# A change to a kernel

A Trainium2 kernel in raw Bass. Each change is traced through the code before it is run; then its result is given, and at the end why.

## The inputs

From the reference program:

~~~python
kernel_name = 'mk_xattn_ffn_d1_seqx_r8_9e84fe'
~~~

The reference program's inputs, by name, type and shape:

~~~text
x: float32 [4, 256, 256]
ctx_1024: float32 [4, 256, 128]
L0_xattn_Wq: float32 [256, 2048]
L0_xattn_Wk: float32 [128, 2048]
L0_xattn_Wv: float32 [128, 2048]
L0_xattn_Wo: float32 [2048, 256]
L0_xattn_gq: float32 [128]
L0_xattn_gk: float32 [128]
L0_ffn_W_fc: float32 [1024, 256]
L0_ffn_W_proj: float32 [256, 1024]
~~~

## The kernel

This version passes the check below. Parts that the changes do not touch are left out, as marked.

~~~python
import math
import concourse.bass as bass
from concourse import mybir
from contextlib import ExitStack
def xattn_ffn(nc, x, ctx, Wq, Wk, Wv, Wo, gq, gk, W_fc, W_proj, out):
    f32 = mybir.dt.float32
    f32r = mybir.dt.float32r
    bf16 = mybir.dt.bfloat16
    ALU = mybir.AluOpType
    ACT = mybir.ActivationFunctionType
    AX = mybir.AxisListType
    P = 128
    B, SQ, DIM = x.shape
    SKV, CD = ctx.shape[1:]
    D = gq.shape[0]
    H = Wq.shape[1] // D
    HID = W_fc.shape[0]
    GROUP = 64
    NT = B * SQ // P
    KC = DIM // P
    HT = HID // P
    HALF = B * SQ // 2
    QT = SQ // P
    KT = SKV // P
    T4 = HALF // P
    PAIRS = H // 2
    STEPS = B * PAIRS
    UT = 2 * KT
    NG = 2 * KC * HID // GROUP
    CHUNKS = 16
    CG = NG // CHUNKS
    EPS = 1e-5
    EPS_F = 2.0 ** -23
    CLIP = 1.00117176771164e-08
# ... lines 35 to 39 left out
    with es:
        def sb(name, shape, dt=f32):
            return es.enter_context(nc.sbuf_tensor(name, shape, dt))
        def sem(name):
            return es.enter_context(nc.semaphore(name))
        xt = sb("xt", [P, NT, DIM])
        ct = sb("ct", [P, NT, CD])
        Wqr = [sb(f"Wqr{i}", [P, KC, 2 * D]) for i in range(2)]
# ... lines 48 to 102 left out
        def kept(place, n):
            part = place[:, n * KC * 2 * D:(n + 1) * KC * 2 * D]
            return part.rearrange("p (c n) -> p c n", c=KC)
# ... lines 106 to 108 left out
        Wqh = [kept(place, n) for place, n in homes]
        Wql = [kept(place, n + 1) for place, n in homes]
# ... lines 111 to 119 left out
        def bank(name):
            return es.enter_context(nc.psum_tensor(name, [P, 512], f32))
# ... lines 122 to 129 left out
        s_g = sem("s_g")
        s_wq = [sem("s_wq0"), sem("s_wq1")]
        s_wk = [sem("s_wk0"), sem("s_wk1")]
        s_wv = sem("s_wv")
# ... lines 134 to 137 left out
        s_const = sem("s_const")
        s_gg = sem("s_gg")
        s_st = sem("s_st")
        s_mv = sem("s_mv")
# ... lines 142 to 165 left out
        wT_dve = sem("wT_dve")
        wqh_done = sem("wqh_done")
        wql_done = sem("wql_done")
        wkh_done = sem("wkh_done")
        wkl_done = sem("wkl_done")
# ... lines 171 to 186 left out
        exp_done = [sem("exp_done0"), sem("exp_done1")]
        rec_done = [sem("rec_done0"), sem("rec_done1")]
        pn_done = [sem("pn_done0"), sem("pn_done1")]
        pt_done = [sem("pt_done0"), sem("pt_done1")]
        pth_done = [sem("pth_done0"), sem("pth_done1")]
        ptl_done = [sem("ptl_done0"), sem("ptl_done1")]
        av_done = [sem("av_done0"), sem("av_done1")]
        oh_done = [sem("oh_done0"), sem("oh_done1")]
        ol_done = [sem("ol_done0"), sem("ol_done1")]
        y_done = sem("y_done")
        x1_done = sem("x1_done")
        s_table = sem("s_table")
        ssek0_done = sem("ssek0_done")
        rk0_done = sem("rk0_done")
        f1_done = sem("f1_done")
        hr_done = sem("hr_done")
        hs_done = sem("hs_done")
        sh_done = sem("sh_done")
        sl_done = sem("sl_done")
        h4_done = sem("h4_done")
        ha_done = sem("ha_done")
        f2_done = sem("f2_done")
        fs_done = sem("fs_done")
        fv_done = sem("fv_done")
        fr_done = sem("fr_done")
        yo_done = sem("yo_done")
        WARM = 26
# ... lines 214 to 219 left out
        X_CALLS = [(0, bT[0]), (1, bB), (2, bB), (3, bB), (0, bB), (1, bB), (2, bB), (3, bT[1])]
        X_AT = {4: 2, 6: 3, 7: 4, 12: 5, 20: 6, 28: 7}
        C_TILES = [slice(0, KT), slice(KT, KT + 4), slice(KT + 4, NT)]
        def pair(n):
            return 0 <= n < STEPS
        T_AT = {5: 0, 6: 1, 7: 2, 10: 3, 11: 4, 12: 5, 13: 6, 14: 7, 15: 8, 18: 9, 19: 10, 20: 11, 21: 12, 22: 13, 23: 14, 26: 15}
        block = es.enter_context(nc.Block())
        @block.sync
        def _(sp):
            def load_k(n):
                if n >= 2:
                    sp.wait_ge(wkl_done, n - 1)
                p = 2 * D * n
                sp.dma_start(Wkr[n % 2][:, :], Wk[:, p:p + 2 * D]).then_inc(s_wk[n % 2], 16)
            def load_q(n):
                if n >= 2:
                    sp.wait_ge(wql_done, n - 1)
                p = 2 * D * n
                sp.dma_start(Wqr[n % 2][:, :, :],
                             Wq.rearrange("(c p) n -> p c n", p=P)[:, :, p:p + 2 * D]).then_inc(s_wq[n % 2], 16)
            def load_wo(m):
                hs_ = slice(m * H // 2, (m + 1) * H // 2)
                sp.dma_start(Wor[:, hs_, :], Wo.rearrange("(h p) n -> p h n", p=P)[:, hs_, :]).then_inc(s_wo[m], 16)
            sp.dma_start(xt[:, 0:QT, :], x_v[:, 0:QT, :]).then_inc(s_x[0], 16)
            load_k(0)
            sp.dma_start(ct[:, 0:KT, :], ctx_v[:, 0:KT, :]).then_inc(s_c[0], 16)
            load_q(0)
            sp.dma_start(ct[:, KT:NT, :], ctx_v[:, KT:NT, :]).then_inc(s_c[1], 16)
            load_k(1)
            load_q(1)
            sp.dma_start(Wvr[:, :, :], Wv.rearrange("p (h d) -> p h d", d=D)).then_inc(s_wv, 16)
            load_wo(0)
            load_k(2)
            load_q(2)
            load_wo(1)
            sp.dma_start(xt[:, QT:NT, :], x_v[:, QT:NT, :]).then_inc(s_x[1], 16)
            load_k(3)
            load_q(3)
            for n in range(4, PAIRS):
                load_k(n)
                load_q(n)
            sp.wait_ge(ww_done, PAIRS)
            sp.dma_start(fpr[0].rearrange(flat3).rearrange("p (j d) -> p j d", j=HT),
                         W_fc.rearrange("(j p) d -> p j d", p=P)).then_inc(s_ffn[0], 16)
            sp.dma_start(fpr[1].rearrange(flat3).rearrange("p (t h) -> p t h", t=KC),
                         W_proj.rearrange("(t p) h -> p t h", p=P)).then_inc(s_ffn[1], 16)
            for n in range(NT // 2):
                sp.wait_ge(yo_done, n + 1)
                sp.dma_start(out_v[:, 2 * n:2 * n + 2, :], yo[:, 2 * n:2 * n + 2, :]).then_inc(s_out, 16)
            sp.wait_ge(s_out, 16 * NT // 2)
        @block.gpsimd
        def _(gp):
# ... lines 272 to 279 left out
            def ln_rstd(call, b, rows=1):
                s = slice(b * QT, (b + rows) * QT)
                gp.wait_ge(s_lnv, call)
                gp.tensor_tensor(rstd[:, s], lnv[:, s], mhalf[:, 0:QT * rows], ALU.pow).then_inc(s_rstd, 1)
            def ln_norm(b, call):
                gp.wait_ge(s_rstd, call)
                for t in range(b * QT, (b + 1) * QT):
                    last = gp.tensor_scalar(xn[:, t, :], xt[:, t, :], mv[:, t, 0:1], rstd[:, t:t + 1],
                                            ALU.subtract, ALU.mult)
                last.then_inc(s_xn, 1)
            def split_k_hi(n):
                gp.wait_ge(s_wk[n % 2], 16 * (n // 2 + 1))
                gp.tensor_scalar(Wkh[:, n, :], Wkr[n % 2][:, :], 1.0, 1.0, ALU.mult, ALU.mult).then_inc(wkh_done, 1)
            def split_k_lo(n):
                gp.wait_ge(wkh_done, n + 1)
                gp.tensor_tensor(Wkl[:, n, :], Wkr[n % 2][:, :], Wkh[:, n, :].bitcast(f32),
                                 ALU.subtract).then_inc(wkl_done, 1)
            def split_q_hi(n):
                gp.wait_ge(s_wq[n % 2], 16 * (n // 2 + 1))
                gp.tensor_scalar(Wqh[n], Wqr[n % 2][:, :, :], 1.0, 1.0, ALU.mult, ALU.mult).then_inc(wqh_done, 1)
            def split_q_lo(n):
                gp.wait_ge(wqh_done, n + 1)
                gp.tensor_tensor(Wql[n], Wqr[n % 2][:, :, :], Wqh[n].bitcast(f32), ALU.subtract).then_inc(wql_done, 1)
            def norms(n):
                gp.wait_ge(sqk_done, n + 1)
                gp.wait_ge(sqq_done, n + 1)
                gp.tensor_scalar(sse[:, :], ss[:, :], EPS * D, None, ALU.add).then_inc(sse_done, 1)
                gp.wait_ge(sse_done, n + 1)
                if n >= 1:
                    gp.wait_ge(qn_done, n)
                    gp.wait_ge(kn_done, n)
                gp.tensor_tensor(rr[:, :], sse[:, :], mhalf[:, 0:2 * UT], ALU.pow).then_inc(r_done, 1)
            def norm_p(n, u):
                gp.wait_ge(rec_done[u], n + 1)
                for t in range(QT):
                    last = gp.tensor_scalar(Pr[u][:, t, :], Pr[u][:, t, :], rs[u][:, t:t + 1], 1.0,
                                            ALU.mult, ALU.mult)
                last.then_inc(pn_done[u], 1)
            def ctx_low(b):
                gp.wait_ge(ch_done, b + 1)
                s = slice(KT * b, KT * (b + 1))
                gp.tensor_tensor(cl[:, s, :], ct[:, s, :], ch[:, s, :].bitcast(f32), ALU.subtract).then_inc(cl_done, 1)
            def ternary(c):
                p = c % 2
                gp.wait_ge(t_pn, c + 1)
                if c == 0:
                    gp.wait_ge(ww_done, PAIRS)
                gp.tensor_tensor(wpos[p][:, :, :], wpos[p][:, :, :], wneg[p][:, :, :], ALU.subtract).then_inc(t_dif, 1)
                gp.wait_ge(t_dif, c + 1)
                gp.tensor_tensor(wt[:, CG * c:CG * (c + 1), :], wpos[p][:, :, :],
                                 gsr[p][:, :].unsqueeze(2).broadcast_to([P, CG, GROUP]), ALU.mult).then_inc(t_done, 1)
            split_k_hi(0)
            ln_rstd(1, 0)
            gp.wait_ge(s_xn, 1)
            split_k_lo(0)
            split_q_lo(0)
            ctx_low(0)
            gp.wait_ge(sqk_done, 1)
            gp.tensor_scalar(sse[:, UT:2 * UT], ss[:, UT:2 * UT], EPS * D, None, ALU.add).then_inc(ssek0_done, 1)
            gp.wait_ge(ssek0_done, 1)
            gp.tensor_tensor(rr[:, UT:2 * UT], sse[:, UT:2 * UT], mhalf[:, 0:UT], ALU.pow).then_inc(rk0_done, 1)
            split_k_hi(1)
            split_k_lo(1)
            gp.wait_ge(sqq_done, 1)
            gp.tensor_scalar(sse[:, 0:UT], ss[:, 0:UT], EPS * D, None, ALU.add).then_inc(sse_done, 1)
            gp.wait_ge(sse_done, 1)
            gp.tensor_tensor(rr[:, 0:UT], sse[:, 0:UT], mhalf[:, 0:UT], ALU.pow).then_inc(r_done, 1)
            split_q_hi(1)
            split_q_lo(1)
            split_q_hi(2)
            split_q_lo(2)
            for i in range(-1, STEPS):
                if pair(i + 2):
                    norms(i + 2)
                if i + 3 < PAIRS:
                    split_k_hi(i + 3)
                    split_k_lo(i + 3)
                if i - 2 in T_AT:
                    ternary(T_AT[i - 2])
                if pair(i + 1):
                    norm_p(i + 1, 0)
                if i + 4 < PAIRS:
                    split_q_hi(i + 4)
                    split_q_lo(i + 4)
                if pair(i + 1):
                    norm_p(i + 1, 1)
                if i == 2:
                    ln_rstd(2, 1)
                if i == 5:
                    ln_rstd(3, 2)
                    ln_norm(2, 3)
                if i == 6:
                    ln_rstd(4, 3)
                    ln_norm(3, 4)
                if 5 <= i < B + 4:
                    ctx_low(i - 4)
                if i > PAIRS and i % PAIRS == 2:
                    ln_rstd(B + i // PAIRS, i // PAIRS - 1)
                    ln_norm(i // PAIRS - 1, B + i // PAIRS)
            ln_rstd(2 * B, B - 1)
            def rsqrt_f(g):
                gp.wait_ge(fv_done, g + 1)
                gp.tensor_tensor(fr[:, g * T4:(g + 1) * T4], fv[:, g * T4:(g + 1) * T4], mhalf[:, 0:T4],
                                 ALU.pow).then_inc(fr_done, 1)
            for m in range(2 * HT - 1):
                g, j = divmod(m, HT)
                gp.wait_ge(h4_done, m + 1)
                if j == 0:
                    gp.tensor_scalar(ha[:, g, :], h4[m % 3], 1.0, 1.0, ALU.mult, ALU.mult).then_inc(ha_done, 1)
                else:
                    gp.wait_ge(ha_done, m)
                    gp.tensor_tensor(ha[:, g, :], ha[:, g, :], h4[m % 3], ALU.add).then_inc(ha_done, 1)
# ... lines 392 to 395 left out
        def _(act):
            act.dma_start(gqt[:, :], gq.rearrange("(p o) -> p o", o=1)).then_inc(s_g, 16)
            act.dma_start(gkt[:, :], gk.rearrange("(p o) -> p o", o=1)).then_inc(s_g, 16)
            def ctx_hi(n, src):
                act.wait_ge(ct_turned, n + 1)
                s = C_TILES[n]
                act.activation(cTh[:, s, :].rearrange(flat3), src, ACT.Copy).then_inc(cth_done, 1)
            def ctx_copy(b):
                s = slice(KT * b, KT * (b + 1))
                act.activation(ch[:, s, :], ct[:, s, :], ACT.Copy).then_inc(ch_done, 1)
            def x_hi(call):
                b, src = X_CALLS[call - 1]
                act.wait_ge(x_turned, call)
                act.activation(xTh[:, b, :, :].rearrange(flat3), src[:, :], ACT.Copy).then_inc(xh_done, 1)
            def square_k(n):
                act.wait_ge(k_done, n + 1)
                if n >= 1:
                    act.wait_ge(sse_done, n)
                for j in range(UT):
                    last = act.activation(sqj[:, UT + j, :], bB[:, j * D:(j + 1) * D], ACT.Square,
                                          accum_out=ss[:, UT + j:UT + j + 1])
                last.then_inc(sqk_done, 1)
            def square_q(n):
                act.wait_ge(q_done, n + 1)
                if n >= 1:
                    act.wait_ge(sse_done, n)
                for j in range(UT):
                    last = act.activation(sqj[:, j, :], bA[:, j * D:(j + 1) * D], ACT.Square,
                                          accum_out=ss[:, j:j + 1])
                last.then_inc(sqq_done, 1)
            def q_hi(n):
                act.wait_ge(qt_done, n + 1)
                if n >= 1:
                    act.wait_ge(s_done[1], n)
                act.activation(qh[:, :, :].rearrange(flat3), bT[0][:, :], ACT.Copy).then_inc(qh_done, 1)
            def k_hi(n):
                act.wait_ge(kt_done, n + 1)
                act.activation(kh[:, :, :].rearrange(flat3), bT[1][:, :], ACT.Copy, scale=gg[:, 0:1]).then_inc(kh_done, 1)
            def exps(n, u):
                act.wait_ge(nb_done[u], n + 1)
                if n >= 1:
                    act.wait_ge(pt_done[u], n)
                for t in range(QT):
                    last = act.activation(Pr[u][:, t, :], bS[u][:, t * SKV:(t + 1) * SKV], ACT.Exp,
                                          bias=nb[u][:, t:t + 1], scale=1.0, accum_out=su[u][:, t:t + 1])
                last.then_inc(exp_done[u], 1)
            def p_hi(n, u):
                act.wait_ge(pt_done[u], n + 1)
                if n >= 1:
                    act.wait_ge(av_done[u], n)
                act.activation(PTh[u][:, :, :].rearrange(flat3), bT[u][:, :], ACT.Copy).then_inc(pth_done[u], 1)
            def o_hi(n, u):
                act.wait_ge(av_done[u], n + 1)
                if n >= 1:
                    act.wait_ge(y_done, 2 * n - 1 + u)
                act.activation(Oh[u][:, :], bO[:, u * SQ:(u + 1) * SQ], ACT.Copy).then_inc(oh_done[u], 1)
            def ternary(c):
                half, k = divmod(c, CHUNKS // 2)
                act.wait_ge(s_ffn[half], 16)
                act.activation(wb[:, CG * c:CG * (c + 1), :].rearrange(flat3),
                               fpr[half][:, CG * k:CG * (k + 1), :].rearrange(flat3), ACT.Copy, scale=2.0).then_inc(t_wb, 1)
            def wv_copy(n):
                act.wait_ge(wv_turned, n + 1)
                act.activation(WvT[:, 4 * n:4 * n + 4, :].rearrange(flat3), wv_banks[n][:, :], ACT.Copy).then_inc(wvt_done, 1)
            def ww_hi(n):
                act.wait_ge(ww_done, n + 1)
                act.activation(WWh[:, 2 * n:2 * n + 2, :].rearrange(flat3), ww_banks[n % 2][:, :],
                               ACT.Copy).then_inc(wwh_done, 1)
            def weights(n):
                act.wait_ge(w_turned, n + 1)
                act.activation((w1T[:, n, :] if n < 2 else w2T[:, 4 * (n - 2):4 * (n - 2) + 4, :].rearrange(flat3)),
                               wt_banks[n][:, :].bitcast(bf16), ACT.Copy).then_inc(wT_act, 1)
            def relu(m):
                act.wait_ge(f1_done, m + 1)
                if m >= 2:
                    act.wait_ge(hs_done, m - 1)
                act.activation(hr[m % 2], h_banks[m % 3][:, :], ACT.Relu).then_inc(hr_done, 1)
            def hidden(m):
                g, j = divmod(m, HT)
                bank_ = h_banks[m % 3]
                act.wait_ge(hs_done, m + 1)
                if g == 1:
                    act.wait_ge(f2_done, j + 1)
                elif j >= HT - 2:
                    act.wait_ge(y_done, 2 * (STEPS - HT + 1 + j))
                act.activation(sTh[:, j, :], bank_[:, :], ACT.Copy).then_inc(sh_done, 1)
                if m >= 3:
                    act.wait_ge(ha_done, m - 2)
                act.activation(h4[m % 3], bank_[:, :], ACT.Square).then_inc(h4_done, 1)
            act.wait_ge(s_const, 3)
            act.activation(sqj[:, 0, 0:1], ones[:, :], ACT.Exp).then_inc(s_table, 1)
            ctx_hi(0, bS[0][:, 0:KT * P])
            act.wait_ge(s_wq[0], 16)
            act.activation(Wqh[0], Wqr[0][:, :, :], ACT.Copy).then_inc(wqh_done, 1)
            ctx_copy(0)
            x_hi(1)
            act.wait_ge(s_table, 1)
            square_k(0)
            ctx_hi(1, bS[1][:, :])
            ctx_hi(2, bS[0][:, KT * P:2 * KT * P])
            square_q(0)
            for n in range(H // 4):
                wv_copy(n)
            act.wait_ge(s_gg, 1)
            for i in range(-2, STEPS):
                if pair(i + 1):
                    k_hi(i + 1)
                if pair(i + 2) and i > -2:
                    square_k(i + 2)
                if pair(i - 1):
                    o_hi(i - 1, 1)
                if i == -1:
                    ww_hi(0)
                    ww_hi(1)
                    ww_hi(2)
                    ww_hi(3)
                if i == 0:
                    ww_hi(6)
                    ww_hi(7)
                if i + 2 in T_AT:
                    ternary(T_AT[i + 2])
                if pair(i):
                    p_hi(i, 0)
                    p_hi(i, 1)
                if pair(i + 1):
                    exps(i + 1, 0)
                if pair(i):
                    o_hi(i, 0)
                if pair(i + 2):
                    q_hi(i + 2)
                if i in X_AT:
                    x_hi(X_AT[i])
                if pair(i + 1):
                    exps(i + 1, 1)
                if i == -1:
                    ww_hi(4)
                    ww_hi(5)
                if pair(i + 3):
                    square_q(i + 3)
                if 5 <= i < B + 4:
                    ctx_copy(i - 4)
                if i == STEPS - 2:
                    weights(0)
            weights(2)
            relu(0)
            o_hi(STEPS - 1, 1)
            relu(1)
            for m in range(2 * HT):
                hidden(m)
                if m + 2 < 2 * HT:
                    relu(m + 2)
                if m == 3:
                    x_hi(8)
        @block.tensor
        def _(pe):
            def three(dst, sth, stl, mvh, mvl, start, stop, **kw):
                pe.matmul(dst, sth, mvh, start=start, stop=False, **kw)
                pe.matmul(dst, sth, mvl, start=False, stop=False, **kw)
                return pe.matmul(dst, stl, mvh, start=False, stop=stop, **kw)
            def turn_ctx(n, dst):
                s = C_TILES[n]
                for t in range(s.start, s.stop):
                    last = pe.transpose(dst[:, (t - s.start) * P:(t - s.start + 1) * P], ct[:, t, :], ident[:, :])
                last.then_inc(ct_turned, 1)
            def turn_x(call):
                b, dst = X_CALLS[call - 1]
                pe.wait_ge(s_xn, call)
                for c in range(KC):
                    for t in range(QT):
                        last = pe.transpose(dst[:, (QT * c + t) * P:(QT * c + t + 1) * P],
                                            xn[:, QT * b + t, c * P:(c + 1) * P], ident[:, :])
                last.then_inc(x_turned, 1)
            def keys(n):
                b = n // PAIRS
                pe.wait_ge(wkl_done, min(n + 1, PAIRS))
                if n % PAIRS == 0:
                    pe.wait_ge(ctl_done, min(b + 1, 3))
                if n - 3 in X_AT:
                    pe.wait_ge(xl_done, X_AT[n - 3])
                if n >= 1:
                    pe.wait_ge(kn_done, n)
                for t in range(KT):
                    last = three(bB[:, t * 2 * D:(t + 1) * 2 * D], cTh[:, KT * b + t, :], cTl[:, KT * b + t, :],
                                 Wkh[:, n % PAIRS, :], Wkl[:, n % PAIRS, :], True, True)
                last.then_inc(k_done, 1)
            def queries(n):
                b = n // PAIRS
                pe.wait_ge(wql_done, min(n + 1, PAIRS))
                if n % PAIRS == 0:
                    pe.wait_ge(xl_done, b + 1)
                if n >= 1:
                    pe.wait_ge(qn_done, n)
                for t in range(QT):
                    s = slice(t * P, (t + 1) * P)
                    for c in range(KC):
                        last = three(bA[:, t * 2 * D:(t + 1) * 2 * D], xTh[:, b, c, s], xTl[:, b, c, s],
                                     Wqh[n % PAIRS][:, c, :], Wql[n % PAIRS][:, c, :], c == 0, c == KC - 1)
                last.then_inc(q_done, 1)
            def turn_q(n):
                pe.wait_ge(qn_done, n + 1)
                if n == 0:
                    pe.wait_ge(xl_done, 1)
                if n >= 2:
                    pe.wait_ge(ptl_done[0], n - 1)
                for t in range(QT):
                    for u in range(2):
                        last = pe.transpose(bT[0][:, u * SQ + t * P:u * SQ + (t + 1) * P], qn[:, 2 * t + u, :], ident[:, :])
                last.then_inc(qt_done, 1)
            def turn_k(n):
                pe.wait_ge(kn_done, n + 1)
                if n >= 2:
                    pe.wait_ge(ptl_done[1], n - 1)
                for t in range(KT):
                    for u in range(2):
                        last = pe.transpose(bT[1][:, u * SKV + t * P:u * SKV + (t + 1) * P], kn[:, 2 * t + u, :], ident[:, :])
                last.then_inc(kt_done, 1)
            def scores(n, u):
                if u == 0:
                    pe.wait_ge(ql_done, n + 1)
                    pe.wait_ge(kl_done, n + 1)
                if n == 0:
                    pe.wait_ge(wvt_done, H // 4)
                if n >= 1:
                    pe.wait_ge(exp_done[u], n)
                for t in range(QT):
                    s = slice(t * P, (t + 1) * P)
                    last = three(bS[u][:, t * SKV:(t + 1) * SKV], qh[:, u, s], ql[:, u, s], kh[:, u, :], kl[:, u, :],
                                 True, True)
                last.then_inc(s_done[u], 1)
            def turn_p(n, u):
                pe.wait_ge(pn_done[u], n + 1)
                ahead = min(n + 2, STEPS)
                pe.wait_ge(kl_done if u else ql_done, ahead)
                for t in range(QT):
                    for k in range(KT):
                        last = pe.transpose(bT[u][:, k * SQ + t * P:k * SQ + (t + 1) * P],
                                            Pr[u][:, t, k * P:(k + 1) * P], ident[:, :])
                last.then_inc(pt_done[u], 1)
            def attend(n, u):
                b, p = divmod(n, PAIRS)
                if u == 0 and p == 0:
                    pe.wait_ge(cl_done, b + 1)
                pe.wait_ge(ptl_done[u], n + 1)
                if u == 1:
                    pe.wait_ge(ol_done[0], n + 1)
                elif n >= 1:
                    pe.wait_ge(ol_done[1], n)
                if n == 0 and u == 0:
                    pe.wait_ge(wwl_done, PAIRS - 1)
                for k in range(KT):
                    last = three(bO[:, u * SQ:(u + 1) * SQ], ch[:, KT * b + k, :], cl[:, KT * b + k, :],
                                 PTh[u][:, k, :], PTl[u][:, k, :], k == 0, k == KT - 1)
                last.then_inc(av_done[u], 1)
            def project(n, u):
                b, p = divmod(n, PAIRS)
                pe.wait_ge(ol_done[u], n + 1)
                first = p == 0 and u == 0
                if first and b:
                    pe.wait_ge(x1_done, b)
                if n == 0:
                    pe.wait_ge(wwl_done, PAIRS)
                for t in range(QT):
                    s = slice(t * P, (t + 1) * P)
                    last = three(bY[:, t * DIM:(t + 1) * DIM], Oh[u][:, s], Ol[u][:, s],
                                 WWh[:, 2 * p + u, :], WWl[:, 2 * p + u, :],
                                 first and t == 0, False, skip_group_check=True)
                last.then_inc(y_done, 1)
            def turn_wv(n):
                if n == 2:
                    pe.wait_ge(ctl_done, 3)
                for t in range(4):
                    last = pe.transpose(wv_banks[n][:, t * P:(t + 1) * P], Wvr[:, 4 * n + t, :], ident[:, :])
                last.then_inc(wv_turned, 1)
            def wv_wo(n):
                if n % 4 == 0:
                    pe.wait_ge(s_wo[n // 4], 16)
                pe.wait_ge(wvt_done, n // 2 + 1)
                if n == 0:
                    pe.wait_ge(wvt_done, 2)
                if n >= 2:
                    pe.wait_ge(wwl_done, n - 1)
                for t in range(2):
                    last = pe.matmul(ww_banks[n % 2][:, t * DIM:(t + 1) * DIM], WvT[:, 2 * n + t, :],
                                     Wor[:, 2 * n + t, :], start=True, stop=True)
                last.then_inc(ww_done, 1)
            def turn_w(n):
                if n == 0:
                    pe.wait_ge(t_done, CHUNKS)
                    pe.wait_ge(qn_done, STEPS)
                if n == 1:
                    pe.wait_ge(kn_done, STEPS)
                if n == 2:
                    pe.wait_ge(wT_act, 1)
                if n == 3:
                    pe.wait_ge(wT_dve, 1)
                dst = wt_banks[n][:, :].bitcast(bf16)
                for t in range(8):
                    if n < 2:
                        src = w1b[:, t, n * P:(n + 1) * P]
                    else:
                        j, c = 4 * (n - 2) + t // 2, t % 2
                        src = w2b[:, c, j * P:(j + 1) * P]
                    last = pe.transpose(dst[:, t * P:(t + 1) * P], src, identb[:, :])
                last.then_inc(w_turned, 1)
            pe.wait_ge(s_const, 3)
            for _ in range(WARM):
                pe.transpose(bA[:, 0:P], ident[:, :], ident[:, :])
            pe.wait_ge(s_c[0], 16)
            turn_ctx(0, bS[0][:, 0:KT * P])
            turn_x(1)
            keys(0)
            pe.wait_ge(s_c[1], 16)
            turn_ctx(1, bS[1])
            turn_ctx(2, bS[0][:, KT * P:2 * KT * P])
            queries(0)
            pe.wait_ge(s_wv, 16)
            for n in range(H // 4):
                turn_wv(n)
            for i in range(-2, STEPS):
                if pair(i - 1):
                    attend(i - 1, 1)
                if pair(i):
                    turn_p(i, 0)
                if pair(i - 1):
                    project(i - 1, 0)
                if pair(i + 1):
                    scores(i + 1, 0)
                if pair(i):
                    turn_p(i, 1)
                if pair(i - 1):
                    project(i - 1, 1)
                if pair(i + 1):
                    scores(i + 1, 1)
                if i == -1:
                    wv_wo(4)
                    wv_wo(5)
                if pair(i):
                    attend(i, 0)
                if pair(i + 2):
                    turn_q(i + 2)
                if i in X_AT:
                    pe.wait_ge(kn_done, i + 3)
                    turn_x(X_AT[i])
                if pair(i + 3):
                    queries(i + 3)
                    keys(i + 3)
                if pair(i + 2):
                    turn_k(i + 2)
                if i == -2:
                    wv_wo(0)
                    wv_wo(1)
                    wv_wo(2)
                    wv_wo(3)
                if i == -1:
                    wv_wo(6)
                    wv_wo(7)
                if i == STEPS - 3:
                    turn_w(0)
                if i == STEPS - 2:
                    turn_w(1)
                    turn_w(2)
                    turn_w(3)
            def up(m):
                g, j = divmod(m, HT)
                if m == 0:
                    pe.wait_ge(wT_act, 2)
                    pe.wait_ge(wT_dve, 1)
                if m == 1:
                    pe.wait_ge(wT_dve, 2)
                if m == 2:
                    pe.wait_ge(ptl_done[0], STEPS)
                if j == 0:
                    pe.wait_ge(xl_done, B + 2 * (g + 1))
                if m >= 3:
                    pe.wait_ge(sl_done, m - 2)
                dst = h_banks[m % 3][:, :].rearrange("p (r t) -> p r t", r=2)
                for c in range(KC):
                    w = w1T[:, c, j * P:(j + 1) * P]
                    pe.matmul(dst, w, xTh[:, 2 * g:2 * g + 2, c, :], start=c == 0, stop=False)
                    last = pe.matmul(dst, w, xTl[:, 2 * g:2 * g + 2, c, :], start=False, stop=c == KC - 1)
                last.then_inc(f1_done, 1)
            def down(m):
                g, j = divmod(m, HT)
                pe.wait_ge(sl_done, m + 1)
                if m == 0:
                    for u in range(2):
                        pe.wait_ge(exp_done[u], STEPS)
                if m == HT:
                    pe.wait_ge(x1_done, B)
                    pe.wait_ge(ol_done[1], STEPS)
                for t in range(T4):
                    dst = f_banks[g][t // 2][:, (t % 2) * DIM:(t % 2 + 1) * DIM]
                    s = slice(t * P, (t + 1) * P)
                    for part in (sTh, sTl):
                        last = pe.matmul(dst, part[:, j, s], w2T[:, j, :], start=j == 0 and t % 2 == 0 and part is sTh,
                                         stop=False, skip_group_check=True)
                last.then_inc(f2_done, 1)
            def sums_f(g):
                parts = [ha[:, g, :]]
                if g == 0:
                    pe.wait_ge(ha_done, HT)
                    pe.wait_ge(xl_done, 2 * B)
                else:
                    pe.wait_ge(ha_done, 2 * HT - 1)
                    pe.wait_ge(h4_done, 2 * HT)
# ... lines 801 to 807 left out
            up(0)
            attend(STEPS - 1, 1)
            up(1)
            project(STEPS - 1, 0)
            up(2)
            project(STEPS - 1, 1)
            for m in range(2 * HT):
                if m == 2 * HT - 1:
# ... lines 816 to 824 left out
        def _(dve):
            def ln_first(b, rows=1):
                for t in range(b * QT, (b + rows) * QT):
                    last = dve.bn_stats(stats[:, t, :], xt[:, t, :])
                last.then_inc(s_st, 1)
            def ln_second(b, call, rows=1):
                dve.wait_ge(s_st, call)
                for t in range(b * QT, (b + rows) * QT):
                    last = dve.bn_aggr(mv[:, t, :], stats[:, t, :])
                last.then_inc(s_mv, 1)
                dve.wait_ge(s_mv, call)
                s = slice(b * QT, (b + rows) * QT)
                dve.tensor_scalar(lnv[:, s], mv[:, s, 1], EPS, None, ALU.add).then_inc(s_lnv, 1)
            def ln_norm(b, call):
                dve.wait_ge(s_rstd, call)
                for t in range(b * QT, (b + 1) * QT):
                    last = dve.tensor_scalar(xn[:, t, :], xt[:, t, :], mv[:, t, 0:1], rstd[:, t:t + 1],
                                             ALU.subtract, ALU.mult)
                last.then_inc(s_xn, 1)
            def low(dst, src, hi):
                return dve.tensor_tensor(dst, src, hi.bitcast(f32), ALU.subtract)
            def ctx_lo(n, src):
                dve.wait_ge(cth_done, n + 1)
                s = C_TILES[n]
                low(cTl[:, s, :].rearrange(flat3), src, cTh[:, s, :].rearrange(flat3)).then_inc(ctl_done, 1)
            def x_lo(call):
                b, src = X_CALLS[call - 1]
                dve.wait_ge(xh_done, call)
                low(xTl[:, b, :, :].rearrange(flat3), src[:, :], xTh[:, b, :, :].rearrange(flat3)).then_inc(xl_done, 1)
            def q_norm(n):
                dve.wait_ge(r_done, n + 1)
                if n >= 1:
                    dve.wait_ge(qt_done, n)
                dve.tensor_tensor(qn[:, :, :], bA[:, :].rearrange("p (t d) -> p t d", t=UT),
                                  rr[:, 0:UT].unsqueeze(2).broadcast_to([P, UT, D]), ALU.mult).then_inc(qn_done, 1)
            def k_norm(n):
                if n == 0:
                    dve.wait_ge(rk0_done, 1)
                else:
                    dve.wait_ge(kt_done, n)
                dve.tensor_tensor(kn[:, :, :], bB[:, :].rearrange("p (t d) -> p t d", t=UT),
                                  rr[:, UT:2 * UT].unsqueeze(2).broadcast_to([P, UT, D]), ALU.mult).then_inc(kn_done, 1)
            def q_lo(n):
                dve.wait_ge(qh_done, n + 1)
                low(ql[:, :, :].rearrange(flat3), bT[0][:, :], qh[:, :, :].rearrange(flat3)).then_inc(ql_done, 1)
            def k_lo(n):
                dve.wait_ge(kh_done, n + 1)
                dve.scalar_tensor_tensor(kl[:, :, :].rearrange(flat3), bT[1][:, :], gg[:, 0:1],
                                         kh[:, :, :].rearrange(flat3).bitcast(f32),
                                         ALU.mult, ALU.subtract).then_inc(kl_done, 1)
            def maxes(n, u):
                dve.wait_ge(s_done[u], n + 1)
                dve.tensor_reduce(nb[u][:, :], bS[u][:, :].rearrange("p (t k) -> p t k", t=QT), AX.X,
                                  ALU.max, negate=True).then_inc(nb_done[u], 1)
            def recip(n, u):
                dve.wait_ge(exp_done[u], n + 1)
                if n >= 1:
                    dve.wait_ge(pn_done[u], n)
                dve.reciprocal(rs[u][:, :], su[u][:, :]).then_inc(rec_done[u], 1)
            def p_lo(n, u):
                dve.wait_ge(pth_done[u], n + 1)
                low(PTl[u][:, :, :].rearrange(flat3), bT[u][:, :], PTh[u][:, :, :].rearrange(flat3)).then_inc(ptl_done[u], 1)
            def o_lo(n, u):
                dve.wait_ge(oh_done[u], n + 1)
                low(Ol[u][:, :], bO[:, u * SQ:(u + 1) * SQ], Oh[u][:, :]).then_inc(ol_done[u], 1)
            def t_scale(c):
                w2x = wb[:, CG * c:CG * (c + 1), :]
                dve.wait_ge(t_wb, c + 1)
                dve.tensor_reduce(gsum[:, :], w2x, AX.X, ALU.add, apply_absolute_value=True).then_inc(t_sum, 1)
                if c >= 2:
                    dve.wait_ge(t_done, c - 1)
                dve.wait_ge(t_sum, c + 1)
                dve.tensor_scalar(gsr[c % 2][:, :], gsum[:, :], 0.5 / GROUP, CLIP, ALU.mult, ALU.max).then_inc(t_scr, 1)
            def t_compare(c):
                w2x = wb[:, CG * c:CG * (c + 1), :]
                scale = gsr[c % 2][:, :].unsqueeze(2).broadcast_to([P, CG, GROUP])
                dve.wait_ge(t_scr, c + 1)
                dve.tensor_tensor(wpos[c % 2][:, :, :], w2x, scale, ALU.is_gt)
                dve.scalar_tensor_tensor(wneg[c % 2][:, :, :], w2x, -1.0, scale, ALU.mult, ALU.is_gt).then_inc(t_pn, 1)
            def residual(b):
                dve.wait_ge(y_done, 2 * PAIRS * (b + 1))
                dst = xt[:, QT * b:QT * (b + 1), :].rearrange(flat3)
                dve.tensor_tensor(dst, bY[:, :], dst, ALU.add).then_inc(x1_done, 1)
            def ww_lo(n):
                dve.wait_ge(wwh_done, n + 1)
                s = slice(2 * n, 2 * n + 2)
                low(WWl[:, s, :].rearrange(flat3), ww_banks[n % 2][:, :], WWh[:, s, :].rearrange(flat3)).then_inc(wwl_done, 1)
            def weights(n):
                dve.wait_ge(w_turned, n + 1)
                dve.tensor_copy((w1T[:, n, :] if n < 2 else w2T[:, 4 * (n - 2):4 * (n - 2) + 4, :].rearrange(flat3)),
                                wt_banks[n][:, :].bitcast(bf16)).then_inc(wT_dve, 1)
            dve.wait_ge(s_x[0], 16)
            ln_first(0)
            ln_second(0, 1)
            ctx_lo(0, bS[0][:, 0:KT * P])
            ln_norm(0, 1)
            dve.wait_ge(s_g, 32)
            dve.scalar_tensor_tensor(gg[:, :], gqt[:, :], math.sqrt(D), gkt[:, :], ALU.mult, ALU.mult).then_inc(s_gg, 1)
            x_lo(1)
            ctx_lo(1, bS[1][:, :])
            ctx_lo(2, bS[0][:, KT * P:2 * KT * P])
            k_norm(0)
            q_norm(0)
            q_lo(0)
            for i in range(-1, STEPS):
                if pair(i + 1):
                    k_lo(i + 1)
                if pair(i - 1):
                    o_lo(i - 1, 1)
                if i == -1:
                    ww_lo(0)
                    ww_lo(1)
                    ww_lo(2)
                    ww_lo(3)
                if i == 0:
                    ww_lo(6)
                    ww_lo(7)
                if pair(i + 1):
                    maxes(i + 1, 0)
                if pair(i):
                    p_lo(i, 0)
                if pair(i + 2):
                    q_norm(i + 2)
                if pair(i + 1):
                    maxes(i + 1, 1)
                    recip(i + 1, 0)
                if pair(i + 2):
                    k_norm(i + 2)
                if pair(i):
                    p_lo(i, 1)
                    o_lo(i, 0)
                if i > 0 and i % PAIRS == 0:
                    residual(i // PAIRS - 1)
                if pair(i + 2):
                    q_lo(i + 2)
                if i in X_AT:
                    x_lo(X_AT[i])
                if pair(i + 1):
                    recip(i + 1, 1)
                if i == -1:
                    ww_lo(4)
                    ww_lo(5)
                if i - 1 in T_AT:
                    t_compare(T_AT[i - 1])
                if i in T_AT:
                    t_scale(T_AT[i])
                if i == 1:
                    dve.wait_ge(s_x[1], 16)
                    ln_first(1)
                    ln_second(1, 2)
                if i == 2:
                    ln_first(2)
                    ln_second(2, 3)
                if i == 3:
                    ln_norm(1, 2)
                if i == 4:
                    ln_first(3)
                    ln_second(3, 4)
                if i > PAIRS and i % PAIRS == 1:
                    ln_first(i // PAIRS - 1)
                    ln_second(i // PAIRS - 1, B + i // PAIRS)
                if i == STEPS - 2:
                    weights(1)
            def relu_square(m):
                dve.wait_ge(hr_done, m + 1)
                u = h_banks[m % 3][:, :]
                dve.tensor_tensor(u, u, hr[m % 2], ALU.mult).then_inc(hs_done, 1)
            def hidden_lo(m):
                dve.wait_ge(sh_done, m + 1)
                dve.wait_ge(h4_done, m + 1)
                low(sTl[:, m % HT, :], h_banks[m % 3][:, :], sTh[:, m % HT, :]).then_inc(sl_done, 1)
            def mean_square(g):
                dve.wait_ge(fs_done, g + 1)
                dve.tensor_scalar(fv[:, g * T4:(g + 1) * T4], fs_bank[:, g * T4:(g + 1) * T4], 1.0 / HID, EPS_F,
                                  ALU.mult, ALU.add).then_inc(fv_done, 1)
            def finish(g, half):
                dve.wait_ge(fr_done, g + 1)
                dve.wait_ge(f2_done, HT * (g + 1))
                for t in range(2):
                    src = f_banks[g][half][:, t * DIM:(t + 1) * DIM]
                    n = g * T4 + 2 * half + t
                    last = dve.scalar_tensor_tensor(yo[:, n, :], src, fr[:, n:n + 1], xt[:, n, :], ALU.mult, ALU.add)
                last.then_inc(yo_done, 1)
            weights(3)
            relu_square(0)
            o_lo(STEPS - 1, 1)
            relu_square(1)
            hidden_lo(0)
            relu_square(2)
            hidden_lo(1)
            residual(B - 1)
            dve.wait_ge(x1_done, B)
            ln_first(B - 1)
            ln_second(B - 1, 2 * B)
            ln_norm(B - 1, 2 * B)
            for m in range(2, 2 * HT):
                if m + 1 < 2 * HT:
# ... lines 1022 to 1034 left out
_INS = ['x', 'ctx_1024', 'L0_xattn_Wq', 'L0_xattn_Wk', 'L0_xattn_Wv', 'L0_xattn_Wo', 'L0_xattn_gq', 'L0_xattn_gk',
        'L0_ffn_W_fc', 'L0_ffn_W_proj']
def kernel(**inputs):
# ... lines 1038 to 1043 left out
    for name in _INS:
        a = np.ascontiguousarray(inputs[name])
        arrays[f"in_{name}"] = a
        args.append(nc.dram_tensor(f"in_{name}", a.shape, mybir.dt.from_np(a.dtype), kind="ExternalInput").ap())
    args.append(nc.dram_tensor("out", arrays["in_x"].shape, mybir.dt.float32, kind="ExternalOutput").ap())
# ... lines 1049 to 1052 left out
~~~

## The check

Each version is built for the chip and then run in the instruction-level simulator with its race detector on. The run must end, and the outputs must be finite and agree with the reference within bounds. A version can fail by a data race, a semaphore race, a deadlock, NaN or inf, wrong values, a read of memory that it has not written, or a refusal by the build. The simulator fills memory that was never written with NaN and refuses most reads of bytes that still belong to an earlier tile. The race detector takes semaphore waits and drains, with what follows from them, as order. Queue order serves between TensorE's matmuls and transposes, except in the row-tile case below; on another engine it does not order a compute instruction's write after an earlier compute instruction's read, whatever the distance. It also counts as data races, when nothing orders them, two engines on one PSUM bank and 32-partition quadrant, reads included; two matmuls from different row tiles of one tiling mode into one bank and quadrant; and two Pool instructions in which different Q7 cores both read or both write the same 16 partitions, the cores being counted from each operand's start partition. A wait on an engine's compute instruction covers its earlier compute instructions. Most reads of SBUF or PSUM bytes last written under another tensor's name are refused, padding included.

## Change 1, to the kernel above

~~~diff
--- before.py
+++ after.py
@@ -196,6 +196,9 @@
         y_done = sem("y_done")
         x1_done = sem("x1_done")
         s_table = sem("s_table")
+        wqh0_done = sem("wqh0_done")
+        wqh1_done = sem("wqh1_done")
+        wql1_done = sem("wql1_done")
         ssek0_done = sem("ssek0_done")
         rk0_done = sem("rk0_done")
         f1_done = sem("f1_done")
@@ -232,8 +235,10 @@
                 p = 2 * D * n
                 sp.dma_start(Wkr[n % 2][:, :], Wk[:, p:p + 2 * D]).then_inc(s_wk[n % 2], 16)
             def load_q(n):
-                if n >= 2:
-                    sp.wait_ge(wql_done, n - 1)
+                if n == 3:
+                    sp.wait_ge(wql1_done, 1)
+                elif n >= 2:
+                    sp.wait_ge(wql_done, max(n - 2, 1))
                 p = 2 * D * n
                 sp.dma_start(Wqr[n % 2][:, :, :],
                              Wq.rearrange("(c p) n -> p c n", p=P)[:, :, p:p + 2 * D]).then_inc(s_wq[n % 2], 16)
@@ -298,7 +303,10 @@
                 gp.wait_ge(s_wq[n % 2], 16 * (n // 2 + 1))
                 gp.tensor_scalar(Wqh[n], Wqr[n % 2][:, :, :], 1.0, 1.0, ALU.mult, ALU.mult).then_inc(wqh_done, 1)
             def split_q_lo(n):
-                gp.wait_ge(wqh_done, n + 1)
+                if n == 0:
+                    gp.wait_ge(wqh0_done, 1)
+                else:
+                    gp.wait_ge(wqh_done, n - 1)
                 gp.tensor_tensor(Wql[n], Wqr[n % 2][:, :, :], Wqh[n].bitcast(f32), ALU.subtract).then_inc(wql_done, 1)
             def norms(n):
                 gp.wait_ge(sqk_done, n + 1)
@@ -333,19 +341,17 @@
             gp.wait_ge(s_xn, 1)
             split_k_lo(0)
             split_q_lo(0)
-            ctx_low(0)
             gp.wait_ge(sqk_done, 1)
             gp.tensor_scalar(sse[:, UT:2 * UT], ss[:, UT:2 * UT], EPS * D, None, ALU.add).then_inc(ssek0_done, 1)
             gp.wait_ge(ssek0_done, 1)
             gp.tensor_tensor(rr[:, UT:2 * UT], sse[:, UT:2 * UT], mhalf[:, 0:UT], ALU.pow).then_inc(rk0_done, 1)
-            split_k_hi(1)
-            split_k_lo(1)
             gp.wait_ge(sqq_done, 1)
             gp.tensor_scalar(sse[:, 0:UT], ss[:, 0:UT], EPS * D, None, ALU.add).then_inc(sse_done, 1)
             gp.wait_ge(sse_done, 1)
             gp.tensor_tensor(rr[:, 0:UT], sse[:, 0:UT], mhalf[:, 0:UT], ALU.pow).then_inc(r_done, 1)
-            split_q_hi(1)
-            split_q_lo(1)
+            split_k_hi(1)
+            split_k_lo(1)
+            ctx_low(0)
             split_q_hi(2)
             split_q_lo(2)
             for i in range(-1, STEPS):
@@ -486,7 +492,7 @@
             act.activation(sqj[:, 0, 0:1], ones[:, :], ACT.Exp).then_inc(s_table, 1)
             ctx_hi(0, bS[0][:, 0:KT * P])
             act.wait_ge(s_wq[0], 16)
-            act.activation(Wqh[0], Wqr[0][:, :, :], ACT.Copy).then_inc(wqh_done, 1)
+            act.activation(Wqh[0], Wqr[0][:, :, :], ACT.Copy).then_inc(wqh0_done, 1)
             ctx_copy(0)
             x_hi(1)
             act.wait_ge(s_table, 1)
@@ -494,49 +500,48 @@
             ctx_hi(1, bS[1][:, :])
             ctx_hi(2, bS[0][:, KT * P:2 * KT * P])
             square_q(0)
+            act.wait_ge(s_gg, 1)
+            k_hi(0)
             for n in range(H // 4):
                 wv_copy(n)
-            act.wait_ge(s_gg, 1)
-            for i in range(-2, STEPS):
-                if pair(i + 1):
+            q_hi(0)
+            square_q(1)
+            for i in range(-1, STEPS):
+                if pair(i + 1) and i >= 0:
                     k_hi(i + 1)
-                if pair(i + 2) and i > -2:
+                if pair(i + 2):
                     square_k(i + 2)
                 if pair(i - 1):
                     o_hi(i - 1, 1)
-                if i == -1:
-                    ww_hi(0)
-                    ww_hi(1)
-                    ww_hi(2)
-                    ww_hi(3)
-                if i == 0:
-                    ww_hi(6)
-                    ww_hi(7)
                 if i + 2 in T_AT:
                     ternary(T_AT[i + 2])
+                if i == 0:
+                    for n in range(4, PAIRS):
+                        ww_hi(n)
                 if pair(i):
                     p_hi(i, 0)
                     p_hi(i, 1)
+                if i == STEPS - 1:
+                    weights(2)
                 if pair(i + 1):
                     exps(i + 1, 0)
+                if i == STEPS - 2:
+                    weights(0)
                 if pair(i):
                     o_hi(i, 0)
+                if i == -1:
+                    for n in range(4):
+                        ww_hi(n)
                 if pair(i + 2):
                     q_hi(i + 2)
                 if i in X_AT:
                     x_hi(X_AT[i])
                 if pair(i + 1):
                     exps(i + 1, 1)
-                if i == -1:
-                    ww_hi(4)
-                    ww_hi(5)
                 if pair(i + 3):
                     square_q(i + 3)
                 if 5 <= i < B + 4:
                     ctx_copy(i - 4)
-                if i == STEPS - 2:
-                    weights(0)
-            weights(2)
             relu(0)
             o_hi(STEPS - 1, 1)
             relu(1)
@@ -580,7 +585,10 @@
                 last.then_inc(k_done, 1)
             def queries(n):
                 b = n // PAIRS
-                pe.wait_ge(wql_done, min(n + 1, PAIRS))
+                if n == 1:
+                    pe.wait_ge(wql1_done, 1)
+                else:
+                    pe.wait_ge(wql_done, min(max(n, 1), PAIRS - 1))
                 if n % PAIRS == 0:
                     pe.wait_ge(xl_done, b + 1)
                 if n >= 1:
@@ -708,10 +716,14 @@
             turn_ctx(1, bS[1])
             turn_ctx(2, bS[0][:, KT * P:2 * KT * P])
             queries(0)
+            turn_k(0)
             pe.wait_ge(s_wv, 16)
             for n in range(H // 4):
                 turn_wv(n)
-            for i in range(-2, STEPS):
+            turn_q(0)
+            queries(1)
+            keys(1)
+            for i in range(-1, STEPS):
                 if pair(i - 1):
                     attend(i - 1, 1)
                 if pair(i):
@@ -727,8 +739,10 @@
                 if pair(i + 1):
                     scores(i + 1, 1)
                 if i == -1:
-                    wv_wo(4)
-                    wv_wo(5)
+                    wv_wo(0)
+                    wv_wo(1)
+                    wv_wo(2)
+                    wv_wo(3)
                 if pair(i):
                     attend(i, 0)
                 if pair(i + 2):
@@ -741,18 +755,15 @@
                     keys(i + 3)
                 if pair(i + 2):
                     turn_k(i + 2)
-                if i == -2:
-                    wv_wo(0)
-                    wv_wo(1)
-                    wv_wo(2)
-                    wv_wo(3)
                 if i == -1:
+                    wv_wo(4)
+                    wv_wo(5)
                     wv_wo(6)
                     wv_wo(7)
                 if i == STEPS - 3:
                     turn_w(0)
+                    turn_w(1)
                 if i == STEPS - 2:
-                    turn_w(1)
                     turn_w(2)
                     turn_w(3)
             def up(m):
@@ -916,29 +927,29 @@
             dve.wait_ge(s_x[0], 16)
             ln_first(0)
             ln_second(0, 1)
+            ln_norm(0, 1)
             ctx_lo(0, bS[0][:, 0:KT * P])
-            ln_norm(0, 1)
             dve.wait_ge(s_g, 32)
             dve.scalar_tensor_tensor(gg[:, :], gqt[:, :], math.sqrt(D), gkt[:, :], ALU.mult, ALU.mult).then_inc(s_gg, 1)
             x_lo(1)
+            dve.wait_ge(s_wq[1], 16)
+            dve.tensor_copy(Wqh[1], Wqr[1][:, :, :]).then_inc(wqh1_done, 1)
+            dve.wait_ge(wqh1_done, 1)
+            dve.tensor_tensor(Wql[1], Wqr[1][:, :, :], Wqh[1].bitcast(f32), ALU.subtract).then_inc(wql1_done, 1)
             ctx_lo(1, bS[1][:, :])
             ctx_lo(2, bS[0][:, KT * P:2 * KT * P])
             k_norm(0)
+            k_lo(0)
             q_norm(0)
             q_lo(0)
             for i in range(-1, STEPS):
-                if pair(i + 1):
+                if pair(i + 1) and i >= 0:
                     k_lo(i + 1)
                 if pair(i - 1):
                     o_lo(i - 1, 1)
-                if i == -1:
-                    ww_lo(0)
-                    ww_lo(1)
-                    ww_lo(2)
-                    ww_lo(3)
                 if i == 0:
-                    ww_lo(6)
-                    ww_lo(7)
+                    for n in range(4, PAIRS):
+                        ww_lo(n)
                 if pair(i + 1):
                     maxes(i + 1, 0)
                 if pair(i):
@@ -947,6 +958,11 @@
                     q_norm(i + 2)
                 if pair(i + 1):
                     maxes(i + 1, 1)
+                if i == STEPS - 2:
+                    weights(1)
+                if i == STEPS - 1:
+                    weights(3)
+                if pair(i + 1):
                     recip(i + 1, 0)
                 if pair(i + 2):
                     k_norm(i + 2)
@@ -955,15 +971,15 @@
                     o_lo(i, 0)
                 if i > 0 and i % PAIRS == 0:
                     residual(i // PAIRS - 1)
+                if i == -1:
+                    for n in range(4):
+                        ww_lo(n)
                 if pair(i + 2):
                     q_lo(i + 2)
                 if i in X_AT:
                     x_lo(X_AT[i])
                 if pair(i + 1):
                     recip(i + 1, 1)
-                if i == -1:
-                    ww_lo(4)
-                    ww_lo(5)
                 if i - 1 in T_AT:
                     t_compare(T_AT[i - 1])
                 if i in T_AT:
@@ -983,8 +999,6 @@
                 if i > PAIRS and i % PAIRS == 1:
                     ln_first(i // PAIRS - 1)
                     ln_second(i // PAIRS - 1, B + i // PAIRS)
-                if i == STEPS - 2:
-                    weights(1)
             def relu_square(m):
                 dve.wait_ge(hr_done, m + 1)
                 u = h_banks[m % 3][:, :]
@@ -1005,7 +1019,6 @@
                     n = g * T4 + 2 * half + t
                     last = dve.scalar_tensor_tensor(yo[:, n, :], src, fr[:, n:n + 1], xt[:, n, :], ALU.mult, ALU.add)
                 last.then_inc(yo_done, 1)
-            weights(3)
             relu_square(0)
             o_lo(STEPS - 1, 1)
             relu_square(1)
~~~

### Trace

1. Hunks in order.
 - New semaphores `wqh0_done`, `wqh1_done`, `wql1_done`.
 - `load_q`: waits on `wql_done` renumbered; n=3 uses `wql1_done`.
 - `split_q_lo`: waits `wqh0_done` for n=0, else `wqh_done, n - 1`.
 - Pool prologue: split 1 of Wq removed; `split_k` 1 and `ctx_low(0)` moved later.
 - ACT: Wqh[0] signals `wqh0_done`; `k_hi(0)`, `q_hi(0)`, `square_q(1)` leave the loop, which starts at -1; `ww_hi` and `weights` moved.
 - PE: `queries` waits renumbered; `turn_k(0)` precedes `turn_wv`; `wv_wo` 0-3 and 4-7 moved into i=-1; `turn_w(1)` moved to STEPS-3.
 - DVE: `ln_norm(0, 1)` before `ctx_lo(0)`; new copy and subtract for Wqh[1]/Wql[1]; `k_lo(0)`, `ww_lo`, `weights` moved.

2. Sizes: `wv_wo(7)` and `wwl_done, PAIRS` give PAIRS=8 and H=16. X_CALLS names batches 0-3, so B=4 and STEPS=32. UT=4 tiles of D=128 fill one 512-column bank, with KT=QT=2.

3. Counts of `wql_done`. Pool now increments for n=0,2,3,...,7, giving 1,2,3,...,7. `queries(0)` waits 1; `queries(2)` waits 2, which is split 2; `queries(7)` waits 7; later ones stay at 7. `queries(1)` waits `wql1_done`; `queries(9)` follows that wait on PE. `wqh_done` is Pool only: split 2 gives 1 and `n - 1` is 1; split 7 gives 6. These agree.

4. Is a raw Wq buffer reloaded too early? `load_q(2)` waits 1, so `split_q_lo(0)` has read Wqr[0], itself after ACT's read by `wqh0_done`. `load_q(3)` waits `wql1_done`, after both DVE reads. `load_q(4)` waits 2 (split 2), `load_q(7)` waits 5 (split 5). Each matches its slot. DVE's wait `s_wq[1], 16` cannot be met by the third load's increments, because that load is issued after `wql1_done`.

5. New DVE operations: `tensor_copy(Wqh[1], Wqr[1])` is fp32 SBUF to the same destination view that Pool wrote, followed by `wait_ge(wqh1_done, 1)`. The Trainium skill's VectorE page says its drain does not make a same-engine read-after-write safe; this wait supplies the order. The subtract bitcasts as the Pool form did. The definition of `homes` is left out; the printed lines show no other early writer of those bytes. Rounding happens on the write, and Wql takes up the rest.

6. Start-up order. PE: ctx 0, x 1, keys 0, ctx 1 and 2, queries 0, turn_k 0, turn_wv 0-3, turn_q 0, queries 1, keys 1. `turn_k(0)` needs kn 1: `k_norm(0)` follows `ctx_lo(2)`, fed by ACT's `ctx_hi(2)` and Pool's `rk0_done`. DVE's wait on `s_wq[1]` needs only `load_q(1)`, issued without a wait. `k_lo(0)` needs `k_hi(0)`, which follows `square_q(0)`, with queries 0 already issued. Pool's `sqq_done` needs the same. `keys(1)` needs wkl 2, which Pool gives after `r_done`. Nothing circles.

7. Does `k_lo(0)` read `gg` unordered? ACT waits `s_gg` before `k_hi(0)`, and DVE then waits `kh_done`; the order follows.

8. PSUM at start-up. `turn_ctx(2)` shares bS[0] with `ctx_lo(0)`, now later on DVE; `keys(0)` waited `ctl_done` 1 before it. bT[0] takes `turn_q(0)` only after `xl_done` 1. bB is overwritten by `keys(1)` after kn 1, which follows `square_k(0)` through `rk0_done`; bA by `queries(1)` after qn 1, similarly. The lists `wv_banks` and `ww_banks` are left out. Their waits (`ctl_done` 3, `wvt_done` in scores, `wwl_done` 7 and 8 in attend and project) fit bO, bY, bS and bO, bY. `turn_k(0)` uses bT[1], for which these guards make no claim.

9. Could i=-1 deadlock? PE: scores 0, wv_wo 0-3, turn_q 1, queries 2, keys 2, turn_k 1, wv_wo 4-7. ACT: square_k 1, exps(0,0), ww_hi 0-3, q_hi 1, exps(0,1), square_q 2; then k_hi 1, square_k 2, ww_hi 4-7. DVE: maxes, q_norm 1, maxes, recip, k_norm 1, ww_lo 0-3, q_lo 1, recip; then k_lo 1, ww_lo 4-7.
 `wv_wo(2)` needs wwl 1: DVE gets there once norms 1 is done, and that needs `square_k(1)` and `square_q(1)`, both before exps(0,0). `wv_wo(6)` needs wwl 5, that is `ww_lo(4)` behind `k_lo(1)`, which needs `turn_k(1)`, issued before `wv_wo(4)`. `ww_hi(4)` stands behind `square_k(2)`, and `keys(2)` is also earlier. The chain runs.

10. Middle: `turn_q(1)` overwrites bT[0]; scores(0,0) already waited `ql_done` 1, and `turn_k(1)` is covered by `kl_done` 1. `k_hi(1)` rewrites kh after exps(0,1), whose `nb_done[1]` follows scores(0,1). `attend(0,0)` waits wwl 7, `ww_lo(6)`, which clears bO if it is `ww_banks[0]`. Pool's rewrite of `sse` in norms 1 is after its pow read: sqq 2 follows queries 1, qn 1 and `r_done` 1.

11. Tail. At i=29 `turn_k(31)` has already waited kn 32, so `turn_w(1)`'s wait is met; kn 32 also covers `square_k(31)` through q_norm 31's `r_done`. `t_done` 16 comes at Pool i=28. `turn_w(2)` and `turn_w(3)` at i=30 need `wT_act` 1 and `wT_dve` 1: ACT's `weights(0)` follows exps(31,0), and DVE's `weights(1)` follows maxes(31,1), both fed by scores issued earlier. `weights(2)` and `weights(3)` at i=31 need w_turned 3 and 4, from PE i=30. `up(0)` waits `wT_act` 2 and `wT_dve` 1, `up(1)` waits `wT_dve` 2. The places of w1T and w2T are left out, so an overlap of theirs cannot be judged.

12. Weighing. No fault emerged on the printed lines. The riskiest new access is DVE's write and split of Wqh[1]; `wql1_done` closes it towards PE and the load, and `wqh1_done` within DVE. What stays open is hidden aliasing of `homes`, w1T and w2T with the earlier write times. The forecast is a pass.

Verdict before the run: it passes the check (chance of passing: 84 in 100).

### Result

The version passed the check.

## Why change 1 passed

A near version deadlocked:

~~~text
DeadlockException: Deadlock detected!
simulate(): machine quiescent with 27 timeline(s) still parked — deadlock:
  core 0 I-158: parked on SemWait { wait: SyncWait { sync_type: semaphore, id: 170, ant_name: Some("rec_done1"), wait_mode: sem_ge_imm, wait_value: Some(1), wait_reg: None }, receive_overhead_ns: 35 }
  core 0 I-2270: parked on SemWait { wait: SyncWait { sync_type: semaphore, id: 135, ant_name: Some("wwl_done"), wait_mode: sem_ge_imm, wait_value: Some(1), wait_reg: None }, receive_overhead_ns: 29 }
[cut]
~~~

From that version to this one:

~~~diff
--- before.py
+++ after.py
@@ -530,4 +530,7 @@
                 if pair(i):
                     o_hi(i, 0)
+                if i == -1:
+                    for n in range(4):
+                        ww_hi(n)
                 if pair(i + 2):
                     q_hi(i + 2)
@@ -536,7 +539,4 @@
                 if pair(i + 1):
                     exps(i + 1, 1)
-                if i == -1:
-                    for n in range(4):
-                        ww_hi(n)
                 if pair(i + 3):
                     square_q(i + 3)
@@ -972,4 +972,7 @@
                 if i > 0 and i % PAIRS == 0:
                     residual(i // PAIRS - 1)
+                if i == -1:
+                    for n in range(4):
+                        ww_lo(n)
                 if pair(i + 2):
                     q_lo(i + 2)
@@ -978,7 +981,4 @@
                 if pair(i + 1):
                     recip(i + 1, 1)
-                if i == -1:
-                    for n in range(4):
-                        ww_lo(n)
                 if i - 1 in T_AT:
                     t_compare(T_AT[i - 1])
~~~

The tight place is the trip i = -1. PE issues `wv_wo(0)` to `wv_wo(3)` before `turn_q(1)`, and `wv_wo(2)` carries `pe.wait_ge(wwl_done, n - 1)`, here 1. So `ww_lo(0)` must be reachable before anything that needs `turn_q(1)`. In the passing version, ACT runs `ww_hi(0..3)` ahead of `q_hi(1)`, and DVE runs `ww_lo(0..3)` ahead of `q_lo(1)`. Before them DVE waits for the scores, `exps(0, 0)`, `norms(1)`, `turn_q(0)` and `turn_k(0)`, none of which needs `turn_q(1)`.

The near version put both loops later. `q_hi(1)` waits `qt_done` 2, which `turn_q(1)` gives, but that stands on PE behind `wv_wo(2)`. `q_lo(1)` waits `q_hi(1)`, and `ww_lo(0)` stands behind `q_lo(1)`: a closed cycle. The message fits: `wwl_done` at 1 is the wait of `wv_wo(2)`. `rec_done1` at 1 is Pool's `norm_p(0, 1)`, whose `recip(0, 1)` needs `exps(0, 1)`, queued after `q_hi(1)`. Moving only one of the loops would leave a cycle (not run).

The rule fits the message: each engine's stream parks at an unmet `wait_ge`, so later increments on it do not come until that wait is met.

On a chip. No chip run of this version is shown, and a pass in the simulator leaves that open.

The trace in hindsight. The forecast was right. Step 9 decided it: its orders place `ww_hi 0-3` before `q_hi 1` and `ww_lo 0-3` before `q_lo 1`, but it never says that `turn_q(1)` behind `wv_wo(2)` makes those places necessary. Step 12 ranked the Wqh[1] split as riskiest instead.

Step 1 is false in "4-7 moved into i=-1": `wv_wo(4)` to `wv_wo(7)` were already there, and only 0-3 came from i=-2. Step 4 is false in "the third load's increments": `load_q(3)` is the fourth Wq load and the second on `s_wq[1]`.

Steps 5, 8 and 11 left `homes`, `wv_banks`, `ww_banks`, `w1T` and `w2T` open; the pass settles them for the checker only.

To carry over. When a producer, converter and consumer loop move across several in-order engine streams, check each wait inside the producer loop: the instruction that meets it must not be queued behind one that needs work the producer's engine issues after that loop.
